# A change to a kernel

A Trainium2 kernel in raw Bass. Each change is traced through the code before it is run; then its result is given, and at the end why.

## The inputs

From the reference program:

~~~python
kernel_name = 'mk_gnn_preln_d1_gnn_r8_b86b4c'
_drawn_inputs = setup_inputs
def setup_inputs(seed: int=0):
    np.random.seed(seed)
    _w = jnp.asarray
    def _rec_inputs():
        import jax
        import jax.numpy as jnp
        _gk = jax.random.key(seed)
        x = -0.000202 + 1 * jax.random.normal(jax.random.fold_in(_gk, 1), (12500, 64), jnp.float32)
        src = jax.random.randint(jax.random.fold_in(_gk, 2), (400000,), 0, 12500, jnp.int32)
        dst = jax.random.randint(jax.random.fold_in(_gk, 3), (400000,), 0, 12500, jnp.int32)
        _o = jnp.argsort(dst, stable=True)
        src = src[_o]
        dst = dst[_o]
        return (x, src, dst)
    x, src, dst = _rec_inputs()
    def _L0_gnn_setup():
        import jax, jax.numpy as jnp
        import numpy as np
        N = 12500
        E = 150000
        D = 64
        L = 3
        key = jax.random.key(seed)
        ks = jax.random.split(key, 8)
        s = 1.0 / np.float32(np.sqrt(D))
        x = jax.random.normal(ks[0], (N, D), jnp.float32)
        edge_index = jax.random.randint(ks[1], (2, E), 0, N, dtype=jnp.int32)
        W1 = jax.random.normal(ks[2], (L, D, D), jnp.float32) * s
        b1 = jnp.zeros((L, D), jnp.float32)
        W2 = jax.random.normal(ks[3], (L, D, D), jnp.float32) * s
        b2 = jnp.zeros((L, D), jnp.float32)
        Wf = jax.random.normal(ks[4], (D, D), jnp.float32) * s
        bf = jnp.zeros((D,), jnp.float32)
        return {'x': x, 'edge_index': edge_index, 'W1': W1, 'b1': b1, 'W2': W2, 'b2': b2, 'Wf': Wf, 'bf': bf}
    _L0_gnn_all = _L0_gnn_setup()
    _L0_gnn_in = {k: v for k, v in _L0_gnn_all.items() if k in ('W1', 'b1', 'W2', 'b2', 'Wf', 'bf')}
    del _L0_gnn_all
    return {'x': x, 'src': src, 'dst': dst, 'L0_gnn_W1': _L0_gnn_in['W1'], 'L0_gnn_b1': _L0_gnn_in['b1'], 'L0_gnn_W2': _L0_gnn_in['W2'], 'L0_gnn_b2': _L0_gnn_in['b2'], 'L0_gnn_Wf': _L0_gnn_in['Wf'], 'L0_gnn_bf': _L0_gnn_in['bf']}
def setup_inputs(seed=0):
    import zlib
    import numpy as np
    out = dict(_drawn_inputs(seed))
    spreads = {'L0_gnn_b1': (0.0, 0.1), 'L0_gnn_b2': (0.0, 0.1), 'L0_gnn_bf': (0.0, 2.0)}
    factors = {'x': 119.276}
    for name, (base, spread) in spreads.items():
        noise = np.random.default_rng([zlib.crc32(name.encode()), seed]).standard_normal(out[name].shape)
        drawn = base * np.exp(spread * noise) if base else spread * noise
        out[name] = jnp.asarray(drawn.astype(out[name].dtype))
    for name, factor in factors.items():
        out[name] = (out[name] * factor).astype(out[name].dtype)
    return out
~~~

## The kernel

This version passes the check below. Parts that the changes do not touch are left out, as marked.

~~~python
from contextlib import ExitStack
import numpy as np
import concourse.bass as bass
from concourse import mybir
from concourse.alu_op_type import AluOpType as ALU
F32, F16, F8 = mybir.dt.float32, mybir.dt.float16, mybir.dt.float8e4
I32, U16, U8 = mybir.dt.int32, mybir.dt.uint16, mybir.dt.uint8
ACT = mybir.ActivationFunctionType
AX = mybir.AxisListType
ds = bass.ds
P = 128
N, D, L, E = 12500, 64, 3, 400000
KT = -(-N // P)
NP = KT * P
TAIL = N - (KT - 1) * P
HALF = NP // 2
HALF_T = KT // 2
REST = (N - (HALF_T - 1) * 2 * P) // 2
HROWS = 2
HI = 32
LP = 25
HBYTES = LP * HI * 4
ROWB = HROWS * HBYTES
WIN = 128
WT = NP // 2 // P
EVENS = -(-WT // 2)
def pair_at(place):
    return 2 * place if place < EVENS else 2 * (place - EVENS) + 1
GRAN = 16
EP = 125
EC = E // EP
FAN = EC // GRAN
LAST_START = (E - WIN) // GRAN
KG = 7
GROUPS = WT // KG
KINDS = 3
RK_UNIT = 16.0
COUNT_UNIT = 2.0 ** -9
WEIGHT_UNIT = 2.0 ** -6
NIBBLE = 16
BUILD = WT
HG = 4
SLOTS = 2
HW = P // HG
QN = 8
QW = P // QN
FEW = 4
FEW_FROM = 32
PITCH = 512 // 8
WORDS = 2 * 13
CPITCH = WORDS + 2
COLS = 2 * WORDS + 1
PSLOTS = 2
TURNED = 3
LAG = 2
WR = 6
NB = 448
SBB = 2
SBC = NB * SBB * 2
SBH = SBC // 2
SBT = SBC // P
SB = NP // SBC
CK = 7
CH = KT // CK
RING = 4
ROUND = 2
ROUNDS = CH // ROUND
UNITS = ROUNDS * SB
AHEAD = KG + 1
FUSED = BUILD - AHEAD
RING0 = 4
MB = 4
BLOCKS = -(-HALF_T // MB)
FINISH = [(0, 4), (4, 3)]
WIDE = 2
SLOT_LOADS = [len(range(s, CH, RING)) for s in range(RING)]
EARLY = {1: CH - 4, 2: CH - 2}
EARLY_PEAKS = {1: 2 * (SB - 2), 2: 2 * (SB - 1)}
SCALED = 2.0 ** 10
SCALED_LIMIT = 2.0 ** 15
EPS = 1e-5
LN_SUM_TO_MEAN = 1.0 / D
CONSTANTS = 12
CAST_AT = [0, 2]
X_PIECES = [(0, 3), (3, 4), (4, 7)]
def gnn_kernel(nc, x, src, dst, W1, b1, W2, b2, Wf, bf, out):
    ctx = ExitStack()
    with ctx:
        def sb(name, shape, dt):
            return ctx.enter_context(nc.sbuf_tensor(name, shape, dt))
        def sem(name):
            return ctx.enter_context(nc.semaphore(name))
        def scratch(name, shape, dt):
            return nc.dram_tensor(name, shape, dt, kind="Internal").ap()
# ... lines 95 to 108 left out
        W2b = sb("W2b", [P, L, P], F32)
# ... lines 110 to 113 left out
        message_bias = sb("message_bias", [P, L, D], F32)
# ... lines 115 to 117 left out
        ones = sb("ones", [P, P], F32)
# ... lines 119 to 127 left out
        peak = sb("peak", [P, BUILD], F32)
# ... lines 129 to 140 left out
        uS = sb("uS", [P, MB * P], F32)
        b1_next = sb("b1_next", [P, L], F32)
        bf_last = sb("bf_last", [P, D], F32)
        ARENA = 107008
        arena = sb("arena", [P, ARENA], U8)
        def view(at, shape, dt, rows=P):
            size = {F32: 4, I32: 4, F16: 2, U16: 2, U8: 1}[dt]
            n = size * int(np.prod(shape))
            assert at % 4 == 0 and at + n <= ARENA
            v = arena[0:rows, at:at + n].bitcast(dt)
            if len(shape) == 2:
                v = v.rearrange("p (a b) -> p a b", a=shape[0])
            if len(shape) == 3:
                v = v.rearrange("p (a b c) -> p a b c", a=shape[0], b=shape[1])
            return v, at + n
# ... lines 156 to 165 left out
        def by_units(a):
            return a.rearrange("p (c g) -> p c g", g=GRAN)
# ... lines 168 to 200 left out
        def ring(slot):
            return ring0[:, slot, :] if slot < RING0 else ring_last
        so_far = msg[:].rearrange("p k d -> p (k d)").rearrange("p (s b n) -> p s b n", s=SB, b=SBB)
        def kept_sums(st, b):
            return so_far[:, st, b, :]
# ... lines 206 to 226 left out
        ps = ctx.enter_context(nc.psum_tensor("ps", [P, 8, 512], F32))
# ... lines 228 to 250 left out
        def link(ins, eng):
            chain[0] += 1
            ins.then_inc(s["vector_chain"], 1)
            eng.wait_ge(s["vector_chain"], chain[0])
        passed = {e: sem(f"waits_passed_{e}") for e in ("sync", "scalar", "tensor", "gpsimd")}
        def wait_alone(eng, semaphore, value):
            eng.wait_ge(semaphore, value)
            if not isinstance(value, int):
                eng.sem_inc(passed[{"SP": "sync", "Activation": "scalar", "PE": "tensor", "Pool": "gpsimd"}[eng.engine.name]], 1)
        TILE_SIGNALS = {"tensor": [3] + [6] * (L - 1) + [4], "scalar": [2] + [4] * (L - 1) + [3],
                        "vector": [2] + [3] * (L - 1) + [3], "loaded": [16] + [32] * (L - 1) + [48],
                        "stored": [16] + [32] * (L - 1) + [16]}
        EDGE_CHUNKS = E // P
        BOTH = (slice(0, 2 * EVENS), slice(2 * EVENS, KT))
        WEIGHT_LOADS = 16
        def tiles_before(kind, l, t):
            each = TILE_SIGNALS[kind]
            return t * each[l + 1] + KT * sum(each[:l + 1])
        def general(eng, tile, edges):
            eng.wait_ge(s["verdict"], 1)
            fine = eng.value_load(good_i[0:1, 0:1], min_val=0, max_val=1)
            with eng.If(fine < 1):
                for l in range(-1, L):
                    if tile is not None:
                        with eng.Fori(0, KT - 1) as i:
                            tile(l, i)
                        tile(l, KT - 1)
                    if edges is not None and l < L - 1:
                        edges(l + 1)
        halves = msg[:].rearrange("p (k w) d -> p k w d", w=2)
        stacked_h0 = parts[:].rearrange("p k c -> p (k c)").bitcast(F32).rearrange("p (k w d) -> p k w d", w=2, d=D)
        key_bank = ps[:, 3, :].bitcast(F16)[:, 0:KINDS * P].rearrange("p (j c) -> p j c", j=KINDS)
        def product(quarter):
            bank = 4 + 2 * (quarter % PSLOTS)
            return ps[:, bank:bank + 2, :].rearrange("p two n -> p (two n)").rearrange("p (c n) -> p c n", n=PITCH)
        both_products = ps[:, 4:8, :].rearrange("p b n -> p (b n)").rearrange("p (q c n) -> p q c n", q=PSLOTS, n=PITCH)
        SCALE_AT = 2 * BLOCKS + 2
        FUSE_AT = SCALE_AT + 10
        def parts_at(k):
            n = k - SCALE_AT
            if n == 2:
                return (0, 1)
            return (n // 2,) if n % 2 == 0 and 2 <= n // 2 < CH else ()
        def unit_of(j):
            return j - AHEAD if j >= AHEAD else -1
        def half(n):
            return slice(n * D, (n + 1) * D)
        def exchanged(u, b):
            return b * (ROUNDS - 2 - min(u // SB, ROUNDS - 2)) % 2
        def swapped(l, b):
            return b * l % 2
        def chunks_before(g):
            return UNITS * ROUND + g * CH
        TAIL_UNITS = UNITS - FUSED
        def used_before(g):
            return TAIL_UNITS + g * (CH - 1)
        def fan(n):
            return ps[:, (n + 1) % 2 * 4:(n + 1) % 2 * 4 + 4, :].rearrange("p b n -> p (b n)").rearrange(
                "p (c n) -> p c n", n=256)[:, 0:KG, :]
        block = ctx.enter_context(nc.Block())
        @block.sync
        def _(sp):
            def edge_rows(a):
                return a.rearrange("(p c) -> p c", p=EP)
# ... lines 315 to 319 left out
            def pairs(a, odd):
                return a[0:whole, :].rearrange("(k two p w) d -> two p k (w d)", two=2, p=P, w=2)[odd]
            def last_pair(a):
                return a[whole:N, :].rearrange("(p w) d -> p (w d)", w=2)
# ... lines 324 to 335 left out
            def store_h0(odd):
                h0_rows = stacked_h0.rearrange("p k w d -> p k (w d)")
                sp.wait_ge(s["h0_made"], BLOCKS if odd else -(-EVENS // MB))
                if odd:
                    sp.dma_start(pairs(h0_dram, 1), h0_rows[:, EVENS:WT, :]).then_inc(s["h0_stored"], 16)
                else:
                    sp.dma_start(pairs(h0_dram, 0), h0_rows[:, 0:EVENS - 1, :]).then_inc(s["h0_stored"], 16)
                    sp.dma_start(h0_dram[whole:NP, :].rearrange("(p w) d -> p (w d)", w=2),
                                 h0_rows[:, EVENS - 1, :]).then_inc(s["h0_stored"], 16)
            def store_counts(k):
                sp.wait_ge(s["counts_turned"], k + 1)
                j, h = k // HG, k % HG
                for d in range(2):
                    for r in range(HROWS):
                        q = (d * HROWS + r) * HI
                        sp.dma_start(counts_dram[j * 2 + d, h * HW:(h + 1) * HW, r * HBYTES:(r + 1) * HBYTES],
                                     ctile[q:q + HI, k % TURNED, :]).then_inc(counts_stored[k % TURNED], 16)
            def load_round(n):
                u, c = n // ROUND, n % ROUND
                if c == 0 and u % SB == 0:
                    groups = HG * KG * (u // SB + 1)
                    for slot in range(TURNED):
                        sp.wait_ge(counts_stored[slot], 64 * len(range(slot, groups, TURNED)))
                if n >= RING0:
                    sp.wait_ge(s["counts_unpacked"], n - RING0 + 1)
                sp.dma_start(ring0[:, n % RING0, :].rearrange("p (k n) -> p k n", k=CK),
                             counts_rows[ROUND * (u // SB) + c][:, :, u % SB * SBH:(u % SB + 1) * SBH]).then_inc(
                    round_loaded[n % RING0], 16)
# ... lines 364 to 400 left out
            def stretch_rows(a, st, piece, mine):
                lo, hi = X_PIECES[piece]
                place = st * KG + lo
                mine = mine.rearrange("p (k w) d -> p k (w d)", w=2)
                if place <= EVENS - 1 < place + hi - lo:
                    assert hi - lo == 1
                    return last_pair(a), mine[0:REST, lo, :]
                odd = int(place >= EVENS)
                k = place - odd * EVENS
                return pairs(a, odd)[:, k:k + hi - lo, :], mine[:, lo:hi, :]
            def load_x(st):
                for piece in range(len(X_PIECES)):
                    frm, to = stretch_rows(x, st, piece, x_t)
                    sp.dma_start(to, frm).then_inc(s["x_again"], 16)
            def store_out(st):
                sp.wait_ge(s["out_made"], 2 * (st + 1))
                for piece in range(len(X_PIECES)):
                    to, frm = stretch_rows(out, st, piece, out_t)
                    sp.dma_start(to, frm).then_inc(s["out_stored"], 16)
# ... lines 420 to 449 left out
            def edges(l):
                sp.wait_ge(gs["stored"], tiles_before("stored", l, 0))
                sp.wait_ge(gs["zeros_made"], 1)
                sp.dma_start(agg_dram.rearrange("(k p) d -> p k d", p=P), msg[:]).then_inc(gs["agg_cleared"], 16)
                sp.wait_ge(gs["agg_cleared"], 16 * (l + 1))
                with sp.Fori(0, EDGE_CHUNKS) as c:
                    sp.dma_start(e_dst, dst[ds(c * P, P)].unsqueeze(1)).then_inc(es[l]["dst_loaded"], 16)
                    sp.dma_start(e_src, src[ds(c * P, P)].unsqueeze(1)).then_inc(es[l]["src_loaded"], 16)
                    wait_alone(sp, es[l]["added"], c * 16 + 16)
            general(sp, tile, edges)
        @block.gpsimd
        def _(pool):
            nc.gpsimd.memset(msg[:, 2 * EVENS - 2:2 * EVENS, :], 0.0).then_inc(s["x_padded"], 1)
            nc.gpsimd.memset(ones[:], 1.0).then_inc(s["constants_made"], 1)
            for blocks in (W1b, W2b, Wfb):
                nc.gpsimd.memset(blocks[:], 0.0).then_inc(s["blocks_cleared"], 1)
# ... lines 466 to 468 left out
            for a in (node_less, row_base):
                for to, count, base in ((a[:, 0:EVENS], EVENS, 0), (a[:, EVENS:WT], WT - EVENS, 2 * P)):
                    nc.gpsimd.iota(to, pattern=[[4 * P, count]], base=base, channel_multiplier=2,
                                   allow_small_or_imprecise_dtypes=True).then_inc(s["constants_made"], 1)
            nc.gpsimd.iota(row_iota[:], pattern=[[1, P]], base=0, channel_multiplier=0,
                           allow_small_or_imprecise_dtypes=True).then_inc(s["constants_made"], 1)
            nc.gpsimd.iota(word_iota[:], pattern=[[1, WORDS]], base=0, channel_multiplier=0,
                           allow_small_or_imprecise_dtypes=True).then_inc(s["constants_made"], 1)
            pool.wait_ge(s["constants_made"], 7)
            nc.gpsimd.tensor_scalar(node_less[:], node_less[:], 1.0, -0.5, ALU.mult, ALU.add).then_inc(s["constants_made"], 1)
# ... lines 479 to 488 left out
            def gather(t):
                if t % KG == 0 or t < WR:
                    pool.wait_ge(s["starts_found"], min(t // KG, 1) + 1)
                if t >= WR:
                    pool.wait_ge(s["keys_turned"], t - WR + 1)
                pool.indirect_dma_start(win[:, t % WR, :], None, edges_dram.rearrange("(r f) -> r f", f=2 * GRAN),
                                        bass.IndirectOffsetOnAxis(ap=start_i[:, t:t + 1], axis=0)).then_inc(
                    windows_gathered[t % WR], 16)
            def share_peak(l):
                pool.wait_ge(s["peak_made"], l + 1)
                nc.gpsimd.partition_all_reduce(scal[:, l, 1:2], scal[:, l, 0:1], P, bass.bass_isa.ReduceOp.max).then_inc(
                    s["peak_shared"], 1)
            def weigh(k):
                h = k % HG
                pairs = hot_c[:, k % SLOTS, :, 0:WORDS].bitcast(I32)
                pool.wait_ge(s["keys_kept"], k // 2 + 1)
                pool.wait_ge(s["cols_made"], k + 1)
                nc.gpsimd.tensor_tensor(pairs, pairs,
                                        weight_now[:, h * HW:(h + 1) * HW].unsqueeze(2).to_broadcast([P, HW, WORDS // 2]),
                                        ALU.mult).then_inc(s["hots_made"], 1)
# ... lines 509 to 519 left out
            def edges(l):
# ... lines 521 to 523 left out
                with pool.Fori(0, EDGE_CHUNKS) as c:
# ... lines 525 to 531 left out
                    pool.indirect_dma_start(agg_dram, bass.IndirectOffsetOnAxis(ap=e_to, axis=0), e_agg, None,
                                            bounds_check=NP - 1, oob_is_err=False).then_inc(es[l]["added"], 16)
            general(pool, None, edges)
        @block.vector
        def _(dve):
# ... lines 537 to 549 left out
            def node_steps(n):
                places = range(n * KG, (n + 1) * KG)
                for run in ([p for p in places if p < EVENS], [p for p in places if p >= EVENS]):
                    if run:
                        a, b = run[0], run[-1] + 1
                        last = v.tensor_scalar(step[0:EP, a * P:b * P], nodes[:, 0:(b - a) * P], float(2 * P * pair_at(a)), tops,
                                               ALU.add, ALU.is_gt)
                last.then_inc(s["steps_made"], 1)
# ... lines 558 to 575 left out
            def find_starts(groups):
                t = slice(groups.start * KG, groups.stop * KG)
                dve.wait_ge(s["fans_counted"], groups.stop)
                link(v.scalar_tensor_tensor(start_f[:, t], signs[:, t], 0.5, rows_before[:, t], ALU.mult, ALU.add), dve)
                link(v.tensor_scalar(start_f[:, t], start_f[:, t], FAN / 2 - FAN - 1.0, 0.0, ALU.add, ALU.max), dve)
                v.tensor_scalar(start_i[:, t], start_f[:, t], float(LAST_START), None, ALU.min).then_inc(s["starts_found"], 1)
            find_starts(range(0, 1))
            less, var, inv, tmp = (stat[:, j, :] for j in range(4))
# ... lines 584 to 604 left out
            def compare_keys(out, numbers, width, key):
                shape = [P, key.shape[1], width // 2, 2]
                return v.tensor_tensor(out, numbers.rearrange("p (m two) -> p m two", two=2).unsqueeze(1).to_broadcast(shape),
                                       key.unsqueeze(2).to_broadcast(shape), ALU.is_equal)
            def turn_counts(k):
                dve.wait_ge(s["batch_kept"], 2 * k + 2)
                if k >= TURNED:
                    dve.wait_ge(counts_stored[k % TURNED], 64 * (k // TURNED))
                v.transpose(ctile[:, k % TURNED, :].bitcast(I32), stage[:, k % 2, :].bitcast(I32)).then_inc(s["counts_turned"], 1)
            def make_hots(k):
                j, h, slot = k // HG, k % HG, k % SLOTS
                u, w = h // 2, slice(h % 2 * HW, (h % 2 + 1) * HW)
                if h % 2 == 0:
                    dve.wait_ge(s["keys_kept"], j * 2 + u + 1)
                if k >= SLOTS:
                    dve.wait_ge(s["batch_multiplied"], 2 * (k - SLOTS) + 2)
                words = hot_c[:, slot, :, 0:WORDS].rearrange("p c (m two) -> p c m two", two=2)
                compare_keys(words.bitcast(U16), word_iota[:], WORDS, key_now[:, u, 1, w, :]).then_inc(s["cols_made"], 1)
                few = FEW if k >= FEW_FROM else 0
                compare_keys(hot_r[:, slot, few:HW, :].rearrange("p c (m two) -> p c m two", two=2), row_iota[:], P,
                             key_now[:, u, 0, w.start + few:w.stop, :]).then_inc(s["rows_made"], 1)
            def keep_message(m):
                n = min(MB, HALF_T - m * MB)
                if m == 0:
                    dve.wait_ge(s["weights_fused"], 1)
                dve.wait_ge(s["message0_done"], m + 1)
                to = halves[:, m * MB:m * MB + n, :, :]
                v.tensor_tensor(to, ps[:, 2, 0:n * P].rearrange("p (k w d) -> p k w d", w=2, d=D),
                                message_bias[:, 0:1, :].unsqueeze(1).to_broadcast([P, n, 2, D]), ALU.add).then_inc(
                    s["message_kept"], 1)
                dve.wait_ge(s["message_kept"], m + 1)
                v.tensor_reduce(peak[:, m:m + 1], to, AX.XYZ, ALU.max, apply_absolute_value=True).then_inc(
                    s["peak_found"], 1)
            def unpack_low(n):
                dve.wait_ge(round_loaded[n % RING0], 16 * (n // RING0 + 1))
                u, c = n // ROUND, n % ROUND
                if u and c == 0:
                    dve.wait_ge(s["chunks_multiplied"], u)
                elif u:
                    dve.wait_ge(s["sums_done"], SBB * u)
                v.tensor_scalar(spread[:, n % WIDE, 0, :].bitcast(U16), ring0[:, n % RING0, :].bitcast(U16), 0x0F0F, None,
                                ALU.bitwise_and)
            def unpack_high(n):
                v.tensor_scalar(spread[:, n % WIDE, 1, :].bitcast(U16), ring0[:, n % RING0, :].bitcast(U16), 4, 0x0F0F,
                                ALU.logical_shift_right, ALU.bitwise_and).then_inc(s["counts_unpacked"], 1)
            def judge_piece(n):
                if n == 0:
                    dve.wait_ge(s["batch_kept"], BUILD * QN)
                rows = row_edges[:, n * BUILD * QN // KG:(n + 1) * BUILD * QN // KG, :]
                v.tensor_reduce(counted_edges[:, 0, n:n + 1], rows, AX.XY, ALU.add)
                last = v.tensor_reduce(counted_edges[:, 1, n:n + 1], rows, AX.XY, ALU.max)
                if n == KG - 1:
                    link(last, dve)
            def judge():
                v.tensor_reduce(good[:, 0:1], counted_edges[:, 0, :], AX.X, ALU.add)
                link(v.tensor_reduce(good[:, 1:2], counted_edges[:, 1, :], AX.X, ALU.max), dve)
                link(v.tensor_scalar(good[:, 1:2], good[:, 1:2], NIBBLE - 1.0, None, ALU.is_le), dve)
            def find_peak(l, found, peaks):
                dve.wait_ge(s["peak_found"], found)
                v.tensor_reduce(scal[:, l, 0:1], peak[:, 0:peaks], AX.X, ALU.max).then_inc(s["peak_made"], 1)
            def make_scale(l):
                c = [scal[:, l, j:j + 1] for j in range(8)]
                if l:
                    dve.wait_ge(s["peak_shared"], l)
                else:
                    dve.wait_ge(s["peak_spread"], 1)
                    c[1] = ps[:, 2, P:P + 1]
                link(v.tensor_scalar(c[2], c[1], 2.0 ** -100, None, ALU.max), dve)
                link(v.tensor_scalar(c[3].bitcast(I32), c[2].bitcast(I32), 0x7F800000, None, ALU.bitwise_and), dve)
                link(v.reciprocal(c[4], c[3]), dve)
                link(v.tensor_scalar(c[6], c[3], 1.0 / SCALED / COUNT_UNIT, None, ALU.mult), dve)
                v.tensor_scalar(c[5], c[4], SCALED, None, ALU.mult).then_inc(s["scale_made"], 1)
            def lower_parts(l, n):
                t = slice(n * CK, (n + 1) * CK)
                dve.wait_ge(s["scale_made"], l + 1)
                dve.wait_ge(s["upper_made"], l * CH + n + 1)
                v.scalar_tensor_tensor(parts[:, t, D:P], msg[:, t, :], scal[:, l, 5:6], parts[:, t, 0:D], ALU.mult,
                                       ALU.subtract).then_inc(s["parts_made"], 1)
            def check_scale(l):
                dve.wait_ge(s["peak_found"], BLOCKS + l * 2 * SB)
                link(v.tensor_reduce(fits[:, l, 0:1], peak[:, EARLY_PEAKS[l]:2 * SB], AX.X, ALU.max), dve)
                link(v.tensor_scalar(fits[:, l, 1:2], fits[:, l, 0:1], scal[:, l, 5:6], SCALED_LIMIT, ALU.mult, ALU.is_le), dve)
# ... lines 687 to 729 left out
            def add_own(i, b):
                dve.wait_ge(s["hidden0_kept"], BLOCKS)
                dve.wait_ge(s["sums_read"], i * 2 + b + 1)
                if i:
                    dve.wait_ge(s["own_done"], 2 * i)
                cols = slice(b * NB, (b + 1) * NB)
                v.tensor_tensor(U[:, cols], zP[:, cols], hT[:, i * SBH + b * NB:i * SBH + (b + 1) * NB], ALU.add).then_inc(
                    s["u_added"], 1)
            def finish(l, i, w):
# ... lines 739 to 741 left out
                if l < L - 1:
# ... lines 743 to 747 left out
                    v.tensor_reduce(peak[:, ds(i * 2 + w, 1)], to, AX.XYZ, ALU.max,
                                    apply_absolute_value=True).then_inc(s["peak_found"], 1)
                else:
                    to, old = (a.rearrange("p (k w) d -> p k w d", w=2)[:, first:first + n, :, :] for a in (out_t, x_t))
# ... lines 752 to 757 left out
                    dve.wait_ge(s["m_done"], g * 2 + 2)
                    v.tensor_tensor(to, to, bank, ALU.add).then_inc(s["out_made"], 1)
            def stretch(l, i, before, last=False):
                read_sums(*before)
                first = before[0] < l
# ... lines 763 to 792 left out
                if not (last and l == L - 1):
                    unpack(i, l, 0, 1)
                if last and l < L - 1:
                    lower_parts(l + 1, EARLY[l + 1] - 1)
            for k in range(BUILD * HG):
                j, h = k // HG, k % HG
                u = unit_of(j)
                make_hots(k)
                if k >= LAG:
                    turn_counts(k - LAG)
                if h == 0 and u >= 0:
                    unpack_high(ROUND * u)
                    unpack_low(ROUND * u + 1)
                if h == 1 and u >= 0:
                    unpack_high(ROUND * u + 1)
                if h == 3 and 0 <= unit_of(j + 1) < FUSED:
                    unpack_low(ROUND * unit_of(j + 1))
                if k >= 3 and k % 2 == 1 and k // 2 - 1 < BLOCKS:
                    keep_message(k // 2 - 1)
                if k == SCALE_AT - 1:
                    find_peak(0, BLOCKS, BLOCKS)
                if k == SCALE_AT:
                    dve.wait_ge(s["peak_turned"], 1)
                    v.tensor_reduce(scal[0:1, 0, 7:8], ps[0:1, 2, 0:P], AX.X, ALU.max).then_inc(s["peak_row"], 1)
                if k == SCALE_AT + 1:
                    make_scale(0)
                for n in parts_at(k - 2):
                    lower_parts(0, n)
                if k == FUSE_AT + 2:
                    dve.wait_ge(s["weights_fused"], 2)
                    v.tensor_tensor(bf_last[:], bfrow[:], ps[:, 2, 3 * P + L:3 * P + L + D], ALU.add).then_inc(
                        s["weights_fused"], 1)
            turn_counts(BUILD * HG - 2)
            unpack_tail(ROUND * FUSED)
            turn_counts(BUILD * HG - 1)
            unpack_tail(ROUND * FUSED + 1)
            unpack_tail(ROUND * FUSED + 2)
# ... lines 830 to 880 left out
            def edges(l):
                with dve.Fori(0, EDGE_CHUNKS) as c:
# ... lines 883 to 891 left out
                    dve.wait_ge(es[l]["vector"], c * 7 + 4)
                    v.tensor_reduce(e_seen, e_before, AX.X, ALU.add).then_inc(es[l]["vector"], 1)
                    dve.wait_ge(es[l]["vector"], c * 7 + 5)
                    v.scalar_tensor_tensor(e_to, e_seen, 65536.0, e_srcf, ALU.mult, ALU.add).then_inc(
# ... lines 896 to 901 left out
        def _(act):
# ... lines 903 to 911 left out
            for to, frm in weights:
                if to.ndim == 3 and to.shape[0] == P and frm.ndim == 2:
                    to = to.rearrange("p l d -> p (l d)")
                with nc.allow_non_contiguous_dma(reason="192 biases"):
                    act.dma_start(to, frm).then_inc(s["weights_loaded"], 16)
            act.wait_ge(s["constants_made"], CONSTANTS)
            def count_fans(n):
                t = slice(n * KG, (n + 1) * KG)
                act.wait_ge(s["fans_made"], n + 1)
                if n >= 2:
                    act.wait_ge(s["fans_counted"], n - 1)
                for k in range(KG):
                    a.activation(sign_out[:, n % 2, k, :], fan(n)[:, k, 0:FAN], ACT.Sign, scale=-1.0,
                                 bias=node_less[:, n * KG + k:n * KG + k + 1], accum_out=signs[:, n * KG + k:n * KG + k + 1])
                a.copy(rows_before[:, t], fan(n)[:, :, FAN]).then_inc(s["fans_counted"], 1)
            for n in range(GROUPS):
                count_fans(n)
                if n in CAST_AT:
                    half = CAST_AT.index(n)
                    c = slice(half * FAN // 2, (half + 1) * FAN // 2)
                    act.wait_ge(s["columns_cut"], half + 1)
                    a.copy(pk_column[:, c, :], by_units(e5)[:, c, :]).then_inc(s["columns_kept"], 1)
            def copy_weights():
                act.wait_ge(s["weights_loaded"], 16 * WEIGHT_LOADS)
                for l in range(L):
                    a.activation(b2_wide[:, l, :], ones[0:D, :], ACT.Copy, scale=b2s[0:D, l:l + 1])
                act.wait_ge(s["weights_turned"], 1)
                a.copy(turned, ps[:, 2, 0:L * P]).then_inc(s["weights_copied"], 1)
            def keep_message_weights():
                act.wait_ge(s["message_weights_made"], 1)
                a.copy(W2b[:], ps[:, 2, 0:L * P].rearrange("p (l c) -> p l c", l=L))
                a.copy(message_bias[:], ps[:, 1, 0:L * D].rearrange("p (l d) -> p l d", l=L)).then_inc(s["weights_fused"], 1)
            copy_weights()
            keep_message_weights()
            def make_h0(m):
                for k in range(2 * MB * m, min(2 * MB * (m + 1), KT)):
                    last = a.activation(stacked_h0[:, k // 2, k % 2, :], msg[:, k, :], ACT.Relu, scale=stat[:, 2, k:k + 1],
                                        bias=stat[:, 0, k:k + 1])
                last.then_inc(s["h0_made"], 1)
            def relate_rows(t):
                act.wait_ge(windows_gathered[t % WR], 16 * (t // WR + 1))
                if t:
                    act.wait_ge(s["keys_turned"], t)
                a.copy(keys_row[:].rearrange("p j (c g) -> p j c g", g=GRAN), win_keys[:, t % WR, :, :, :])
                a.activation(by_units(rk_now[:]), win_row[:, t % WR, :, :], ACT.Identity, scale=1.0 / RK_UNIT,
                             bias=row_base[:, t:t + 1]).then_inc(s["rows_relative"], 1)
            def keep_keys(t, u):
                if t:
                    act.wait_ge(s["rows_made"], (t - 1) * HG + 2 * u + 2)
                    act.wait_ge(s["hots_made"], (t - 1) * HG + 2 * u + 2)
                act.wait_ge(s["keys_turned"], t + 1)
                a.copy(key_now[:, u, :, :, :], key_bank[:, 0:2, u * P // 2:(u + 1) * P // 2].unsqueeze(3).to_broadcast(
                    [P, 2, P // 2, 2]))
                a.activation(few_now[:, 2 * u:2 * u + 2, :], key_bank[:, 0, u * P // 2:(u + 1) * P // 2].rearrange(
                    "p (h c) -> p h c", h=2)[:, :, 0:FEW], ACT.Copy, scale=-1.0)
                a.copy(weight_now[:, u * P // 2:(u + 1) * P // 2], key_bank[:, 2, u * P // 2:(u + 1) * P // 2]).then_inc(
                    s["keys_kept"], 1)
            relate_rows(0)
# ... lines 970 to 975 left out
            def keep_h0(m):
                n = min(MB, HALF_T - m * MB) * P
                act.wait_ge(s["h0_turned"], m + 1)
                a.copy(hT[:, m * MB * P:m * MB * P + n], ps[:, 1, 0:n]).then_inc(s["h0_kept"], 1)
            make_h0(1)
            def find_few_distances(k):
                if k == FEW_FROM:
                    act.wait_ge(s["keys_kept"], 2 * (k // HG) + 1)
                else:
                    act.wait_ge(s["few_made"], k - FEW_FROM)
                for c in range(FEW):
                    last = a.activation(few_far[:, c, :], row_iota[:], ACT.Abs, bias=few_now[:, k % HG, c:c + 1])
                last.then_inc(s["few_far_found"], 1)
            def make_few_rows(k):
                act.wait_ge(s["few_far_found"], k - FEW_FROM + 1)
                a.activation(hot_r[:, k % SLOTS, 0:FEW, :], few_far[:], ACT.Relu, scale=-RK_UNIT, bias=1.0).then_inc(
                    s["few_made"], 1)
            def keep_batch(q):
                h = q // 2
                if q % 2 == 0 and h >= 2:
                    act.wait_ge(s["counts_turned"], h - 1)
                act.wait_ge(s["batch_multiplied"], q + 1)
                to = stage[:, h % 2, :].rearrange("p (m g two) -> p g m two", g=HI, two=2)[:, q % 2 * QW:(q % 2 + 1) * QW, :, :]
                a.activation(to, product(q)[:, :, 0:2 * LP].rearrange("p c (m two) -> p c m two", two=2), ACT.Copy,
                             scale=1.0 / WEIGHT_UNIT)
                if q % 2:
                    a.activation(row_edges[:, q - 1:q + 1, :], both_products[:, :, :, COLS - 1], ACT.Copy).then_inc(s["batch_kept"], 2)
            def keep_sums(u, b):
                act.wait_ge(s["sums_done"], SBB * u + b + 1)
                if u < SB:
                    act.wait_ge(s["parts_made"], ROUND * (u + 1))
                a.activation(kept_sums(u % SB, b), ps[:, b, 0:NB], ACT.Copy,
                             scale=scal[:, 0, 6:7] if u >= UNITS - 2 * SB else 1.0).then_inc(s["sums_kept"], 1)
            def keep_weights():
                act.wait_ge(s["weights_multiplied"], 1)
                for l in range(L - 1):
                    a.copy(W1b[:, l + 1, :], ps[:, 2, l * P:(l + 1) * P])
                    a.activation(b1_next[:, l:l + 1], ps[:, 2, 3 * P + l:3 * P + l + 1], ACT.Identity, bias=b1s[:, l + 1:l + 2])
                a.copy(Wfb[:], ps[:, 2, (L - 1) * P:L * P]).then_inc(s["weights_fused"], 1)
            def upper_parts(l, n):
                t = slice(n * CK, (n + 1) * CK)
                if l == 1:
                    if n < CH - ROUND:
                        act.wait_ge(s["sums_done"], SBB * (FUSED + 1))
                    else:
                        act.wait_ge(s["sums_done"], SBB * UNITS)
                    act.wait_ge(s["m_kept"], 2 * (n // ROUND + 1))
                if l == 2:
                    last = SB - 1
                    if n < CH - 1:
                        act.wait_ge(s["counts_used"], used_before(last) + n + 1)
                    else:
                        act.wait_ge(s["sums_done"], (UNITS + SB) * SBB)
                    if n >= EARLY[l]:
                        act.wait_ge(s["m_kept"], 2 * l * SB)
                a.activation(parts[:, t, 0:D], msg[:, t, :], ACT.Copy, scale=scal[:, l, 5:6]).then_inc(s["upper_made"], 1)
            for k in range(BUILD * HG):
                j, h = k // HG, k % HG
                b = (k - 1) % HG - (HG - SBB)
                if k and unit_of((k - 1) // HG) >= 0 and b >= 0:
                    keep_sums(unit_of((k - 1) // HG), b)
                if h == 0 and j < BUILD - 1:
                    relate_rows(j + 1)
                if FEW_FROM <= k + 1 < BUILD * HG:
                    find_few_distances(k + 1)
                keep_batch(2 * k)
                if FEW_FROM <= k + 1 < BUILD * HG:
                    make_few_rows(k + 1)
                keep_batch(2 * k + 1)
                if k % 2 == 0 and k // 2 < BLOCKS:
                    if k // 2 + 2 < BLOCKS:
                        make_h0(k // 2 + 2)
                    keep_h0(k // 2)
                if k == 1:
                    act.wait_ge(s["weights_loaded"], 16 * WEIGHT_LOADS)
                if k % 2 == 1 and k // 2 < BLOCKS:
                    m, n = k // 2, min(MB, HALF_T - k // 2 * MB) * P
                    act.wait_ge(s["hidden0_done"], m + 1)
                    if m:
                        act.wait_ge(s["message0_done"], m)
                    a.activation(hT[:, m * MB * P:m * MB * P + n], ps[:, 0, 0:n], ACT.Identity, bias=b1s[:, 0:1])
                    a.activation(uS[:, 0:n], ps[:, 0, 0:n], ACT.Relu, bias=b1s[:, 0:1]).then_inc(s["hidden0_kept"], 1)
                if h in (1, 3) and j < BUILD - 1:
                    keep_keys(j + 1, h // 2)
                for n in parts_at(k):
                    if n == 0:
                        act.wait_ge(s["message_kept"], BLOCKS)
                        act.wait_ge(s["scale_made"], 1)
                        act.wait_ge(s["h0_stored"], 48)
                    upper_parts(0, n)
                if k == FUSE_AT + 1:
                    keep_weights()
            keep_sums(FUSED - 1, SBB - 1)
            for b in range(SBB):
                keep_sums(FUSED, b)
            def epilogue(l, i):
                g = i + l * SB
                for b in range(2):
                    cols = slice(b * NB, (b + 1) * NB)
                    act.wait_ge(s["sums_read" if l else "u_added"], g * 2 + b + 1)
                    a.activation(U[:, cols], U[:, cols], ACT.Relu).then_inc(s["u_kept"], 1)
                for b in range(2 if l < L - 1 else 0):
                    act.wait_ge(s["own_done"], g * 2 + b + 1)
                    a.activation(hT[:, ds(i * SBH + b * NB, NB)], ps[:, 4 + b, 0:NB], ACT.Identity,
                                 bias=b1_next[:, l:l + 1]).then_inc(s["own_kept"], 1)
                    a.activation(V[:, b * NB:(b + 1) * NB], ps[:, 4 + b, 0:NB], ACT.Relu,
                                 bias=b1_next[:, l:l + 1]).then_inc(s["v_kept"], 1)
# ... lines 1083 to 1103 left out
            def tile(l, i):
                pe_before = tiles_before("tensor", l, i)
                relu, plain = ACT.Relu, ACT.Identity
                act.wait_ge(gs["tensor"], pe_before + 1)
                a.copy(zT_g, ps[0:D, 0, 0:P]).then_inc(gs["scalar"], 1)
                if l >= 0:
                    act.wait_ge(gs["tensor"], pe_before + 2)
# ... lines 1111 to 1118 left out
        def _(pe):
            t = nc.tensor
            pe.wait_ge(s["shift_made"], 1)
            pe.wait_ge(s["firsts_made"], 1)
            t.matmul(ps[0:EP, 0, 0:FAN], shift, firsts, start=True, stop=True).then_inc(s["firsts_shifted"], 1)
            pe.wait_ge(s["rises_made"], 1)
            for n in range(GROUPS):
# ... lines 1126 to 1134 left out
            def turn_keys(n):
                pe.wait_ge(windows_gathered[n % WR], 16 * (n // WR + 1))
                pe.wait_ge(s["rows_relative"], n + 1)
                if n:
                    pe.wait_ge(s["keys_kept"], 2 * n)
                t.transpose(key_bank[:, 0, :], rk_now[:], ident16[:])
                for j in range(2):
                    last = t.transpose(key_bank[:, 1 + j, :], keys_row[:, j, :], ident16[:])
                last.then_inc(s["keys_turned"], 1)
            def turn_weights():
                pe.wait_ge(s["weights_loaded"], 16 * WEIGHT_LOADS)
                for l in range(L):
                    last = t.transpose(ps[:, 2, l * P:(l + 1) * P], W2b[:, l, :], ident[:])
                last.then_inc(s["weights_turned"], 1)
            def make_message_weights():
                pe.wait_ge(s["weights_copied"], 1)
                for l in range(L):
                    t.matmul(ps[:, 2, l * P:(l + 1) * P], turned[:, l * P:(l + 1) * P], W1b[:, l, :], start=True, stop=True)
                    last = t.matmul(ps[:, 1, l * D:(l + 1) * D], b2_wide[:, l, :], W1s[0:D, l, :], start=True, stop=True)
                last.then_inc(s["message_weights_made"], 1)
# ... lines 1155 to 1158 left out
            def turn_h0(m):
                pe.wait_ge(s["h0_made"], m + 1)
                if m:
                    pe.wait_ge(s["h0_kept"], m)
                for c in range(min(MB, HALF_T - m * MB)):
                    last = t.transpose(ps[:, 1, c * P:(c + 1) * P],
                                       stacked_h0[:, MB * m + c, :, :].rearrange("p w d -> p (w d)"), ident[:])
                last.then_inc(s["h0_turned"], 1)
# ... lines 1167 to 1174 left out
                        pe.wait_ge(s["batch_kept"], q - PSLOTS + 1)
                    for c in range(QW):
                        w = q % 2 * QW + c
                        last = t.matmul(product(q)[:, c, 0:COLS], hot_r[:, slot, w, :], hot_c8[:, slot, w, 0:COLS], start=True,
                                        stop=True)
                    last.then_inc(s["batch_multiplied"], 1)
            def make_hidden(m):
                n = min(MB, HALF_T - m * MB) * P
                if m == 0:
                    pe.wait_ge(s["weights_loaded"], 16 * WEIGHT_LOADS)
                else:
                    pe.wait_ge(s["hidden0_kept"], m)
                pe.wait_ge(s["h0_kept"], m + 1)
                t.matmul(ps[:, 0, 0:n], W1b[:, 0, :], hT[:, m * MB * P:m * MB * P + n], start=True, stop=True).then_inc(
                    s["hidden0_done"], 1)
            def make_message(m):
                if m == 0:
                    pe.wait_ge(s["weights_fused"], 1)
                pe.wait_ge(s["hidden0_kept"], m + 1)
                if m:
                    pe.wait_ge(s["message_kept"], m)
                for c in range(min(MB, HALF_T - m * MB)):
                    last = t.matmul(ps[:, 2, c * P:(c + 1) * P], uS[:, c * P:(c + 1) * P], W2b[:, 0, :], start=True, stop=True)
                last.then_inc(s["message0_done"], 1)
            def add_kept(u):
                for b in range(SBB):
                    for r in range(2):
                        t.matmul(ps[half(r ^ b), b, 0:NB], ident[half(r), half(r)], kept_sums(u % SB, b)[half(r)], start=True,
                                 stop=False)
            def multiply_tile(tile, wide, k, b, exchange, start, stop):
                at = k * SBH + b * NB
                for part in range(2):
                    for c in range(2):
                        last = t.matmul(ps[half(c), b, 0:NB], parts[:, tile, half(part)],
                                        spread[:, wide, c ^ exchange, at:at + NB].bitcast(F8), start=start and part == 0,
                                        stop=stop and part == 1)
                return last
            def multiply_chunk(u, c, b):
                for k in range(CK):
                    last = multiply_tile((ROUND * (u // SB) + c) * CK + k, c, k, b, exchanged(u, b),
                                         (u < SB or u >= UNITS - SB) and c == 0 and k == 0, c == ROUND - 1 and k == CK - 1)
                return last
            def add_bank(u, h):
                c, b = h // SBB, h % SBB
                if h == 0:
# ... lines 1220 to 1222 left out
                    else:
                        pe.wait_ge(s["hidden0_kept"], BLOCKS)
                    if u >= SB:
                        add_kept(u)
# ... lines 1227 to 1232 left out
            def multiply_weights():
                pe.wait_ge(s["scale_made"], 1)
                for l in range(L):
                    later = W1b[:, l + 1, :] if l < L - 1 else Wfb[:]
                    t.matmul(ps[:, 2, l * P:(l + 1) * P], turned[:, l * P:(l + 1) * P], later, start=True, stop=True)
                    if l < L - 1:
                        t.matmul(ps[:, 2, 3 * P + l:3 * P + l + 1], later, b2s[:, l:l + 1], start=True, stop=True)
                t.matmul(ps[:, 2, 3 * P + L:3 * P + L + D], b2_wide[:, L - 1, :], Wfs[:], start=True, stop=True).then_inc(
                    s["weights_multiplied"], 1)
            for k in range(BUILD * HG):
# ... lines 1243 to 1245 left out
                if k == SCALE_AT:
                    pe.wait_ge(s["peak_made"], 1)
                    t.matmul(ps[0:1, 2, 0:P], scal[:, 0, 0:1], ident[:], start=True, stop=True).then_inc(s["peak_turned"], 1)
                multiply_group(k)
                if k == SCALE_AT:
                    pe.wait_ge(s["peak_row"], 1)
                    t.matmul(ps[:, 2, P:P + 1], ones[0:1, :], scal[0:1, 0, 7:8], start=True, stop=True).then_inc(
                        s["peak_spread"], 1)
                if k % 2 == 0 and k // 2 < BLOCKS:
# ... lines 1255 to 1313 left out
            MLP_AT = {2: (2,), 3: (4,), 4: (5,)}
            pe.wait_ge(s["weights_fused"], 3)
            for u in range(FUSED, UNITS):
                i = u - (UNITS - SB)
# ... lines 1318 to 1343 left out
            def tile(l, i):
# ... lines 1345 to 1349 left out
                if l >= 0:
                    t.matmul(ps[0:D, 1, 0:P], W1s[0:D, l, :], zT_g, start=True, stop=True).then_inc(gs["tensor"], 1)
                    wait_alone(pe, gs["scalar"], act_before + 2)
                    t.matmul(ps[0:D, 2, 0:P], W2s[:, l, :], uT_g, start=True, stop=True).then_inc(gs["tensor"], 1)
                    if l < L - 1:
                        t.matmul(ps[:, 3, 0:D], uT_g, W2s[:, l, :], start=True, stop=True).then_inc(gs["tensor"], 1)
                    wait_alone(pe, gs["scalar"], act_before + 3)
                    h = hT_g
                if l < L - 1:
                    t.matmul(ps[0:D, 4, 0:P], W1s[0:D, l + 1, :], h, start=True, stop=True).then_inc(gs["tensor"], 1)
                    wait_alone(pe, gs["scalar"], act_before + TILE_SIGNALS["scalar"][l + 1])
                    t.matmul(ps[:, 5, 0:D], vT_g, W2s[:, l + 1, :], start=True, stop=True).then_inc(gs["tensor"], 1)
                else:
                    t.matmul(ps[:, 5, 0:D], h, Wfs[:], start=True, stop=True).then_inc(gs["tensor"], 1)
            def edges(l):
                with pe.Fori(0, EDGE_CHUNKS) as c:
                    wait_alone(pe, es[l]["vector"], c * 7 + 2)
                    t.matmul(ps[:, 6, 0:P], ones[:], e_diag, start=True, stop=True).then_inc(es[l]["tensor"], 1)
                    wait_alone(pe, es[l]["vector"], c * 7 + 3)
                    wait_alone(pe, es[l]["messages"], c * 16 + 16)
                    t.matmul(ps[:, 7, 0:D], e_same, e_msg, start=True, stop=True).then_inc(es[l]["tensor"], 1)
            general(pe, tile, edges)
_INS = ["x", "src", "dst", "L0_gnn_W1", "L0_gnn_b1", "L0_gnn_W2", "L0_gnn_b2", "L0_gnn_Wf", "L0_gnn_bf"]
def kernel(**inputs):
# ... lines 1374 to 1379 left out
    for name in _INS:
        a = _np.ascontiguousarray(inputs[name])
        arrays[f"in_{name}_dram"] = a
        args.append(nc.dram_tensor(f"in_{name}_dram", a.shape, _mybir.dt.from_np(a.dtype), kind="ExternalInput").ap())
    args.append(nc.dram_tensor("out_dram", (N, D), _mybir.dt.float32, kind="ExternalOutput").ap())
# ... lines 1385 to 1388 left out
~~~

## The check

Each version is built for the chip and then run in the instruction-level simulator with its race detector on. The run must end, and the outputs must be finite and agree with the reference within bounds. A version can fail by a data race, a semaphore race, a deadlock, NaN or inf, wrong values, a read of memory that it has not written, or a refusal by the build. The simulator fills memory that was never written with NaN and refuses most reads of bytes that still belong to an earlier tile.

## Change 1, to the kernel above

~~~diff
--- before.py
+++ after.py
@@ -623,17 +623,10 @@
                 few = FEW if k >= FEW_FROM else 0
                 compare_keys(hot_r[:, slot, few:HW, :].rearrange("p c (m two) -> p c m two", two=2), row_iota[:], P,
                              key_now[:, u, 0, w.start + few:w.stop, :]).then_inc(s["rows_made"], 1)
-            def keep_message(m):
+            def peak_of_message(m):
                 n = min(MB, HALF_T - m * MB)
-                if m == 0:
-                    dve.wait_ge(s["weights_fused"], 1)
                 dve.wait_ge(s["message0_done"], m + 1)
-                to = halves[:, m * MB:m * MB + n, :, :]
-                v.tensor_tensor(to, ps[:, 2, 0:n * P].rearrange("p (k w d) -> p k w d", w=2, d=D),
-                                message_bias[:, 0:1, :].unsqueeze(1).to_broadcast([P, n, 2, D]), ALU.add).then_inc(
-                    s["message_kept"], 1)
-                dve.wait_ge(s["message_kept"], m + 1)
-                v.tensor_reduce(peak[:, m:m + 1], to, AX.XYZ, ALU.max, apply_absolute_value=True).then_inc(
+                v.tensor_reduce(peak[:, m:m + 1], ps[:, 2, 0:n * P], AX.X, ALU.max, apply_absolute_value=True).then_inc(
                     s["peak_found"], 1)
             def unpack_low(n):
                 dve.wait_ge(round_loaded[n % RING0], 16 * (n // RING0 + 1))
@@ -808,7 +801,7 @@
                 if h == 3 and 0 <= unit_of(j + 1) < FUSED:
                     unpack_low(ROUND * unit_of(j + 1))
                 if k >= 3 and k % 2 == 1 and k // 2 - 1 < BLOCKS:
-                    keep_message(k // 2 - 1)
+                    peak_of_message(k // 2 - 1)
                 if k == SCALE_AT - 1:
                     find_peak(0, BLOCKS, BLOCKS)
                 if k == SCALE_AT:
@@ -1000,6 +993,11 @@
                              scale=1.0 / WEIGHT_UNIT)
                 if q % 2:
                     a.activation(row_edges[:, q - 1:q + 1, :], both_products[:, :, :, COLS - 1], ACT.Copy).then_inc(s["batch_kept"], 2)
+            def keep_message(m):
+                n = min(MB, HALF_T - m * MB)
+                act.wait_ge(s["message0_done"], m + 1)
+                a.copy(halves[:, m * MB:m * MB + n, :, :],
+                       ps[:, 2, 0:n * P].rearrange("p (k w d) -> p k w d", w=2, d=D)).then_inc(s["message_kept"], 1)
             def keep_sums(u, b):
                 act.wait_ge(s["sums_done"], SBB * u + b + 1)
                 if u < SB:
@@ -1055,6 +1053,8 @@
                         act.wait_ge(s["message0_done"], m)
                     a.activation(hT[:, m * MB * P:m * MB * P + n], ps[:, 0, 0:n], ACT.Identity, bias=b1s[:, 0:1])
                     a.activation(uS[:, 0:n], ps[:, 0, 0:n], ACT.Relu, bias=b1s[:, 0:1]).then_inc(s["hidden0_kept"], 1)
+                if k >= 3 and k % 2 == 1 and k // 2 - 1 < BLOCKS:
+                    keep_message(k // 2 - 1)
                 if h in (1, 3) and j < BUILD - 1:
                     keep_keys(j + 1, h // 2)
                 for n in parts_at(k):
@@ -1190,11 +1190,15 @@
             def make_message(m):
                 if m == 0:
                     pe.wait_ge(s["weights_fused"], 1)
-                pe.wait_ge(s["hidden0_kept"], m + 1)
                 if m:
                     pe.wait_ge(s["message_kept"], m)
-                for c in range(min(MB, HALF_T - m * MB)):
-                    last = t.matmul(ps[:, 2, c * P:(c + 1) * P], uS[:, c * P:(c + 1) * P], W2b[:, 0, :], start=True, stop=True)
+                    pe.wait_ge(s["peak_found"], m)
+                n = min(MB, HALF_T - m * MB)
+                t.matmul(ps[:, 2, 0:n * P].rearrange("p (k d) -> p k d", d=D), ones[0:1, :],
+                         message_bias[0:1, 0:1, :].to_broadcast([1, 2 * n, D]), start=True, stop=False)
+                pe.wait_ge(s["hidden0_kept"], m + 1)
+                for c in range(n):
+                    last = t.matmul(ps[:, 2, c * P:(c + 1) * P], uS[:, c * P:(c + 1) * P], W2b[:, 0, :], start=False, stop=c == n - 1)
                 last.then_inc(s["message0_done"], 1)
             def add_kept(u):
                 for b in range(SBB):
~~~

### Trace

1. Hunks in order.
- DVE: `keep_message` becomes `peak_of_message`. The wait on `weights_fused`, the `tensor_tensor` add into `halves` (msg) and the wait on `message_kept` go. A `tensor_reduce` straight from `ps[:, 2, 0:n * P]` into `peak` stays, with `peak_found` +1.
- DVE loop: the call is renamed, at odd k from 3 while `k // 2 - 1 < BLOCKS`.
- ACT: a new `keep_message(m)` waits `message0_done` m+1, copies bank 2 into `halves`, and increments `message_kept`.
- ACT loop: the call sits at the same k, after `hidden0_kept` and before `keep_keys`.
- PE: `make_message` waits for `message_kept` m and `peak_found` m, issues a one-row matmul of `ones[0:1, :]` with the broadcast `message_bias` (start), then waits `hidden0_kept` and accumulates with `start=False`.

2. Numbers. KT = ceil(12500/128) = 98, HALF_T = 49, BLOCKS = ceil(49/4) = 13, SCALE_AT = 28. Block m is read out at k = 2m+3: m=0 at k=3, m=6 at k=15, m=12 at k=27. n is 4 for m = 0..11 and 1 for m = 12.

3. Is the bias matmul legal and right? The output for n=4 is [128, 8, 64], 512 fp32 in one bank. lhsT is [1, 128] and rhs is [1, 8, 64], all fp32, with K=1; the later matmuls have K=128 into the same 128 partitions. For n=1 the output is 128 columns. `message_bias` comes from `b2_wide[:, l, :]` as the stationary operand, whose 128 columns are all equal, so row 0 equals every row. Shapes and values agree with the removed add.

4. Does accumulation hold? The Trainium skill (PSUM page) says a matmul with the first flag clears the written bits of the whole bank and sets them on the columns it writes, and later ones add where bits are set. The bias matmul covers columns 0..n*128, and the c loop adds to those same columns with `start=False`. No other printed write to bank 2 falls between. `stop` is set on the last c only, which the skill says has no hardware effect. Closed by `start=True, stop=False` on the full width.

5. Are `ones` and `message_bias` written before PE reads them at m=0? ACT waits `constants_made` 12 before its work, writes `message_bias` and increments `weights_fused` on that copy. PE waits `weights_fused` 1. The W2b copy just before is on the same ACT queue. Closed, and the same wait frees bank 2 from the weight products that ACT read.

6. Can DVE drop its `weights_fused` wait? `peak_of_message` no longer reads `message_bias`, and `message0_done` m+1 comes from a matmul issued after PE's own wait. Closed.

7. Does ACT overwrite msg too early? `keep_message(0)` at k=3 writes msg tiles 0..7. These held x, read by `make_h0(0)`, an earlier ACT instruction in a line left out, and `make_h0(m)` reads tiles 8m..8m+7 in general. `make_h0(m)` for m≥2 is issued at k = 2(m-2), before k = 2m+3. At m=12, tiles 96 and 97 are read at k=20 and written at k=27. DVE's statistics reads precede the `stat` values ACT uses; the ordering wait is in left-out lines.

8. Do the readers of msg still see it? `upper_parts(0, 0)` comes after `act.wait_ge(s["message_kept"], BLOCKS)`. `lower_parts` waits `upper_made`, which ACT increments after that wait. Ordered.

9. Is there a deadlock? ACT at k=2m+3 issues `hidden0_kept` for block m+1, after waiting `message0_done` m+1, then `keep_message(m)`, whose wait is thus already met for m ≤ 11. PE's `make_message(m+1)` needs `hidden0_kept` m+2, `message_kept` m+1 and `peak_found` m+1. The first two come back to back on ACT, and the third from DVE at the same k as `message_kept` did before. At m=12, DVE needs `message0_done` 13 before `find_peak`, which PE needs at k=28, so the passing order already issues that message before then. PE's exact call places are left out, but no new cycle shows.

10. Do DVE and ACT now meet in bank 2? DVE: `dve.wait_ge(s["message0_done"], m + 1)`, then `tensor_reduce` of `ps[:, 2, 0:n * P]`. ACT: `act.wait_ge(s["message0_done"], m + 1)`, then `a.copy` from `ps[:, 2, 0:n * P]`. Both wait on the same increment. For m=0 both may start at `message0_done` = 1; for m=6 at 7; for m=12 at 13.

Is either held by the other? DVE never waits `message_kept` now, and ACT never waits `peak_found` before the copy. At k=3 ACT's earlier waits concern batches and hidden blocks, none of them an increment made after DVE's reduce. PE waits for both, but only before the next block, so that orders the pair against block m+1 and not against each other.

The passing code had DVE alone read bank 2 here and take the peak from SBUF after `message_kept`. The skill's PSUM page says two engines on the same bank and quadrant at once collide, ScalarE read with VectorE read included, with wrong data returned. Both accesses span all four quadrants of bank 2. This remains open as an unordered bank conflict, repeated for 13 blocks.

11. A second place: at k=28 PE writes `ps[0:1, 2, 0:P]` after `peak_made` 1. Formerly `peak_made` followed DVE's own read of bank 2 and its store. Now it follows only DVE's read, while ACT's `keep_message(12)` reads `ps[:, 2, 0:128]` at k=27. Does another wait order it? `multiply_group` up to k=27 reaches only `batch_kept` up to 54, given by ACT at k=26. A `turn_keys(8)` waiting `keys_kept` 16 would order it, as that comes from ACT's `keep_keys(7, 1)` right after the copy, but its call place is left out. So a write-after-read hazard is possible, not settled.

12. Weighing. The arithmetic, shapes, first reads and semaphore counts close. The unordered pair of PSUM reads in step 10 is met first, at block 0, with both engines released by one semaphore value; step 11 is a possible second fault. The forecast is a PSUM bank conflict reported as a data race. The remaining doubt is whether a conflict of two reads is reported when they carry no data hazard.

Verdict before the run: it fails with a data race (chance of passing: 27 in 100).

### Result

The version failed with a data race.

~~~text
PsumBankConflict: PSUM bank conflict (core 0): Activation READ(ps) and the earlier DVE READ(ps) both use PSUM bank 2, partitions 0-31, and nothing orders them: the earlier instruction is DVE instruction #166 and engine Activation is only synchronized with DVE instructions through #165.
Prior Instruction I-3010 : DVE TensorReduce wait:S[message0_done]>=1 out=[dt.float32@peak_set:[[49, 128], [1, 1]]] in=[dt.float32@ps_set+1024:[[4096, 128], [1, 512]]] op=AluOpType.max axis=AxisListType.X apply_absolute_value=True  update:S[peak_found]++1
Current Instruction I-6174 : ACT TensorCopy wait:S[message0_done]>=1 out=[dt.float32@msg_set:[[6272, 128], [1, 512]]] in=[dt.float32@ps_set+1024:[[4096, 128], [1, 512]]]  update:S[message_kept]++1
~~~

## Trying a fix

Step 10 found it: DVE I-3010 and ACT I-6174 both read bank 2 on `message0_done` >= 1, the pair that nothing orders. A wait on `message_kept` m+1 in `peak_of_message` orders each pair; placed there, it also carries `keep_message(12)` into `peak_made`, closing step 11.

~~~diff
--- before.py
+++ after.py
@@ -627,4 +627,5 @@
                 n = min(MB, HALF_T - m * MB)
                 dve.wait_ge(s["message0_done"], m + 1)
+                dve.wait_ge(s["message_kept"], m + 1)
                 v.tensor_reduce(peak[:, m:m + 1], ps[:, 2, 0:n * P], AX.X, ALU.max, apply_absolute_value=True).then_inc(
                     s["peak_found"], 1)
~~~

ACT's copy now completes before DVE's reduce starts, and PE already waits for both before the next block. ACT's copy at k needs hots that DVE issued earlier in the same iteration, never the reduce of the same block, so no cycle shows. At k=28 `peak_made` follows both reads. What remains is a hidden fault, likely in the ordering of `msg` in left-out lines, now that ACT writes it. Chance of passing: 84 in 100.

The patched version passed the check.

The run confirms that the wait orders the reads of bank 2 in all 13 blocks; the patched version was not run on a chip. It cures the fault and keeps the bias matmul and ACT's copy, giving up the overlap of copy and reduce within a block. DVE's wait on `message0_done` and PE's on `message_kept` are now implied by the others. The claim made before this run, that ACT's copy needs the hots of k, rests on left-out waits of `multiply_group`.

## Why change 1 failed

The deciding rule is one engine at a time per PSUM bank and quadrant, two reads included; it comes from the Trainium skill's PSUM page. Before the change, DVE alone read the message out of PSUM and took the peak from `halves` in SBUF, so no second reader needed ordering.

A chip would be harmed whenever the reads overlap: by that page ScalarE-read with VectorE-read raises `PSUM_COLLISION` and mostly returns wrong data. This kernel was not run on a chip.

The trace in hindsight. The forecast was right. Step 10 decided it, and block 0 is the pair in the message. The result settles the doubt of step 12: two reads with no data hazard are reported. Step 11, PE's write at k=28 against ACT's read of block 12, rested on left-out calls of `turn_keys` and is not shown by the message; its count of 54 for `batch_kept` recounts (q = 55, 55 - 2 + 1). The patched version lacks that hazard: DVE waits `message_kept` 13 before the reduce that leads to `peak_made`. Steps 7 and 9 also leaned on left-out lines.

To carry over. When a second engine comes to access a PSUM bank in the same 32-partition quadrant as another engine, check that the two accesses are ordered with each other, even if both only read; a shared producer semaphore and a later joint wait on PE do not order them.
